# A change to a kernel

A Trainium2 kernel in raw Bass for eight cores. Each change is traced through the code before it is run; then its result is given, and at the end why.

## The inputs

From the reference program:

~~~python
kernel_name = 'mk_recurrent_d1_jaxref_r4_e6d03b'
_drawn_inputs = setup_inputs
def setup_inputs(seed: int=0):
    np.random.seed(seed)
    _w = jnp.asarray
    def _L0_attn_setup():
        import jax, jax.numpy as jnp
        import numpy as np
        B, S, D = (8, 512, 256)
        key = jax.random.key(seed)
        k1, k2, k3, k4 = jax.random.split(key, 4)
        x = jax.random.normal(k1, (B, S, D), dtype=jnp.float32)
        W0 = jax.random.normal(k2, (D, D), dtype=jnp.float32) / jnp.sqrt(jnp.float32(D))
        Wkv = jax.random.normal(k3, (2 * D, D), dtype=jnp.float32) / jnp.sqrt(jnp.float32(D))
        bkv = jax.random.normal(k4, (2 * D,), dtype=jnp.float32) * 0.01
        eta = jnp.float32(0.1)
        return {'x': x, 'W0': W0, 'Wkv': Wkv, 'bkv': bkv, 'eta': eta}
    _L0_attn_in = _L0_attn_setup()
    def _L0_ffn_setup():
        import jax, jax.numpy as jnp
        import numpy as np
        HIDDEN = 256
        NUM_EXPERTS = 16
        TOP_K = 6
        EPS = 1e-10
        key = jax.random.key(seed)
        k1, k2, k3, k4 = jax.random.split(key, 4)
        tokens = jax.random.normal(k1, (4, 512, HIDDEN), dtype=jnp.float32)
        bound = 1.0 / np.sqrt(HIDDEN)
        router_w = jax.random.uniform(k2, (NUM_EXPERTS, HIDDEN), jnp.float32, -bound, bound)
        router_b = jax.random.uniform(k3, (NUM_EXPERTS,), jnp.float32, -bound, bound)
        expert_w = jax.random.normal(k4, (NUM_EXPERTS, HIDDEN, HIDDEN), dtype=jnp.float32) / np.sqrt(HIDDEN)
        return {'tokens': tokens, 'router_w': router_w, 'router_b': router_b, 'expert_w': expert_w}
    _L0_ffn_in = _L0_ffn_setup()
    _d = {'L0_attn_x': _L0_attn_in['x'], 'L0_attn_W0': _L0_attn_in['W0'], 'L0_attn_Wkv': _L0_attn_in['Wkv'], 'L0_attn_bkv': _L0_attn_in['bkv'], 'L0_attn_eta': _L0_attn_in['eta'], 'L0_ffn_router_w': _L0_ffn_in['router_w'], 'L0_ffn_router_b': _L0_ffn_in['router_b'], 'L0_ffn_expert_w': _L0_ffn_in['expert_w']}
    _x0 = _d['L0_attn_x']
    _d['L0_attn_x'] = jax.random.normal(jax.random.fold_in(jax.random.key(seed), 1), (8, 1024, 256), dtype=_x0.dtype)
    del _x0
    return _d
def setup_inputs(seed=0):
    import zlib
    import numpy as np
    out = dict(_drawn_inputs(seed))
    spreads = {}
    factors = {'L0_attn_bkv': 200.0}
    for name, (base, spread) in spreads.items():
        noise = np.random.default_rng([zlib.crc32(name.encode()), seed]).standard_normal(out[name].shape)
        drawn = base * np.exp(spread * noise) if base else spread * noise
        out[name] = jnp.asarray(drawn.astype(out[name].dtype))
    for name, factor in factors.items():
        out[name] = (out[name] * factor).astype(out[name].dtype)
    return out
~~~

## The kernel

This version passes the check below. Parts that the changes do not touch are left out, as marked.

~~~python
import concourse.bass as bass
from concourse import mybir
from contextlib import ExitStack
FP32 = mybir.dt.float32
FP16 = mybir.dt.float16
INT32 = mybir.dt.int32
ALU = mybir.AluOpType
ACT = mybir.ActivationFunctionType
AX = mybir.AxisListType
P = 128
CORES = 8
BATCH, STEPS, D = 8, 1024, 256
COLS = D // CORES
CHUNKS = STEPS * BATCH // P
CHUNK_STEPS = P // BATCH
HALVES = D // P
EXPERTS, TOP_K = 16, 6
VR = COLS + EXPERTS
LN_EPS, EPS = 1e-5, 1e-10
X_SCALE = 256.0
W_TOP = 16384.0
EXPONENT = 0x7F800000
# ... lines 23 to 29 stand in the diff
GROUP_END = [b - 1 for _, b in GROUP_SPANS]
NORM_GROUPS = [(0, 2), (2, 8)] + [(n, n + 8) for n in range(8, CHUNKS, 8)]
NEWTON_STEPS = 3
EARLY_OPS = 3 * NEWTON_STEPS
# ... lines 34 to 54 stand in the diff
N2T = P - 16
FULL_M = 72
PIECES, AHEAD = 12, 4
def program(nc, x_in, state_in, expert_in, bias_in, out):
    ctx = ExitStack()
    with ctx:
        def sb(name, shape, dt=FP32):
            return ctx.enter_context(nc.sbuf_tensor(name, shape, dt))
        def pb(name, shape):
            return ctx.enter_context(nc.psum_tensor(name, shape, FP32))
        def sem(name):
            return ctx.enter_context(nc.semaphore(name))
# ... lines 67 to 76 left out
        ident = sb("ident", [P, P])
# ... lines 78 to 97 left out
        neg_mean = sb("neg_mean", [P, CHUNKS])
        shift = sb("shift", [P, CHUNKS])
# ... lines 100 to 107 stand in the diff
        prod4 = sb("prod4", [P, 2, 64])
        prod8 = sb("prod8", [P, 2, 32])
# ... lines 110 to 121 left out
        denom = sb("denom", [P, G_RING, GROUP])
        rdenom = sb("rdenom", [P, G_RING, GROUP])
        total = sb("total", [P, G_RING, GROUP])
        acc = sb("acc", [P, G_RING, GROUP])
        racc = sb("racc", [P, G_RING, GROUP])
# ... lines 127 to 133 stand in the diff
        z_sum = sb("z_sum", [P, CHUNKS, COLS])
        z = sb("z", [P, G_RING, GROUP, COLS])
        y = sb("y", [P, G_RING, GROUP, COLS])
        th = sb("th", [P, G_RING, GROUP, COLS])
# ... lines 138 to 146 left out
        e_bank = [pb(f"e_bank{n}", [P, EXPERTS, COLS]) for n in range(E_BANKS)]
        t_ps = t_bank[:, :, 0:P]
# ... lines 149 to 176 left out
        scale_step = sem("scale_step")
# ... lines 178 to 189 left out
        xt_ready = sem("xt_ready")
        lo_ready = sem("lo_ready")
# ... lines 192 to 205 left out
        s4_ready = sem("s4_ready")
# ... lines 207 to 214 left out
        step_ready = sem("step_ready")
# ... lines 216 to 224 stand in the diff
        marked = sem("marked")
# ... lines 226 to 230 left out
        gate_ready = sem("gate_ready")
# ... lines 232 to 247 left out
        def end(g):
# ... lines 249 to 259 stand in the diff
        @block.sync
        def _(sp):
# ... lines 262 to 270 left out
            sp.wait_ge(stored, 16 * GROUPS)
        @block.gpsimd
        def _(pool):
            nc.gpsimd.memset(ident[:], 0.0).then_inc(pool_blank, 1)
# ... lines 275 to 290 left out
            def scaled_weights(h):
                pool.wait_ge(scale_step, 7)
                wide = w_scale[:].unsqueeze(2).broadcast_to([P, EXPERTS, COLS])
                nc.gpsimd.tensor_tensor(w_sq[:, h], w_raw[:, h], wide, ALU.mult).then_inc(w_scaled, 1)
            def low_weights(h):
                pool.wait_ge(w_scaled, h + 1)
                pool.wait_ge(w_high, h + 1)
                nc.gpsimd.tensor_tensor(w_lo[:, h], w_sq[:, h], w_hi[:, h], ALU.subtract).then_inc(w_low, 1)
            def newton_step(n, i):
# ... lines 300 to 305 left out
                nc.gpsimd.tensor_tensor(squared[:, i, c], root[i][:, c], root[i][:, c], ALU.mult).then_inc(newton, 1)
                pool.wait_ge(newton, base + 1)
                nc.gpsimd.tensor_tensor(scaled[:, i, c], squared[:, i, c], neg_half_v[:, c],
                                        ALU.mult).then_inc(newton, 1)
# ... lines 310 to 313 left out
                nc.gpsimd.tensor_tensor(root[i + 1][:, c], root[i][:, c], correct[:, i, c],
                                        ALU.mult).then_inc(newton, 1)
                if i == NEWTON_STEPS - 1:
                    pool.wait_ge(newton, base + 4)
# ... lines 318 to 326 stand in the diff
                    pool.wait_ge(err_done, j - S_RING + 1)
# ... lines 328 to 349 stand in the diff
                                        prod[:, j % 3, half:].rearrange("p e c -> p (e c)"),
                                        ALU.add).then_inc(paired, 1)
            def quarters(j):
                pool.wait_ge(paired, j + 1)
                if j >= 3:
                    pool.wait_ge(summed, j - 2)
# ... lines 356 to 360 left out
            def shift_logits(g):
# ... lines 362 to 364 left out
                nc.gpsimd.tensor_tensor(shift_l[:, g % G_RING, 0:size(g)], logit[:, of(g), :],
                                        top[:, of(g), 0:1].broadcast_to([P, size(g), EXPERTS]),
                                        ALU.subtract).then_inc(shifted_l, 1)
            def unscaled_choice(g):
                pool.wait_ge(route[g % G_RING], ROUTE * (g // G_RING) + 1)
                if g >= G_RING:
                    pool.wait_ge(gate_ready, g - G_RING + 1)
                nc.gpsimd.tensor_tensor(sel_u[:, g % G_RING, 0:size(g)], sel[:, g % G_RING, 0:size(g)],
                                        unscale[:].unsqueeze(1).broadcast_to([P, size(g), EXPERTS]),
                                        ALU.mult).then_inc(sel_scaled, 1)
            def before_silu(g):
                pool.wait_ge(summed, end(g))
# ... lines 377 to 382 left out
            def readout(g):
                pool.wait_ge(err_ready, end(g))
                if g >= G_RING:
                    pool.wait_ge(sg_ready, g - G_RING + 1)
                nc.gpsimd.tensor_tensor(y[:, g % G_RING, 0:size(g)], err[:, of(g), :], value[:, of(g), :],
                                        ALU.add).then_inc(y_ready, 1)
            def product(g):
                r, n = g % G_RING, size(g)
                pool.wait_ge(silu_ready, g + 1)
                pool.wait_ge(y_ready, g + 1)
                if g >= G_RING:
                    pool.wait_ge(out_ready, g - G_RING + 1)
                nc.gpsimd.tensor_tensor(sg[:, r, 0:n], silu2[:, r, 0:n], y[:, r, 0:n], ALU.mult).then_inc(sg_ready, 1)
            def output(g):
                pool.wait_ge(sg_ready, g + 1)
                nc.gpsimd.tensor_tensor(result[:, of(g), :], sg[:, g % G_RING, 0:size(g)], x_all[:, of(g), 0:COLS],
                                        ALU.add).then_inc(out_ready, 1)
# ... lines 400 to 413 stand in the diff
                    shift_logits(g)
                if chunk(k + SQUARE):
# ... lines 416 to 429 stand in the diff
                        readout(g)
                for g in range(GROUPS):
                    if SILU_ITER[g] + 1 == k:
                        product(g)
# ... lines 434 to 462 stand in the diff
            output(G62)
        @block.scalar
        def _(act):
            act.dma_start(bias_eta[:], bias_in.broadcast_to([P, VR + 1])).then_inc(small_loaded, 16)
# ... lines 467 to 472 left out
            def normalize(j):
# ... lines 474 to 476 left out
                if j >= X_RING:
# ... lines 478 to 493 stand in the diff
                    act.wait_ge(mem_done, j - X_RING + 1)
                nc.scalar.activation(xt[:, j % X_RING], t_ps, ACT.Copy).then_inc(xt_ready, 1)
            def squares_out(j):
                act.wait_ge(sq_done, j + 1)
                if j >= 2:
                    act.wait_ge(p4_done, j - 1)
                nc.scalar.activation(m2[0:sq_w, j % 2, P:P + sq_w], n2_ps, ACT.Copy).then_inc(n2_ready, 1)
            def turned_squares_out(j):
                act.wait_ge(sq_turned, j + 1)
                nc.scalar.activation(m2[:, j % 2, 0:sq_w], m2_ps, ACT.Copy).then_inc(m2_ready, 1)
            def fourths_out(j):
# ... lines 505 to 507 left out
                nc.scalar.activation(m4[:, j % 2, 0:p4_w], p4_ps, ACT.Copy).then_inc(m4_ready, 1)
            def product4_out(j):
# ... lines 510 to 512 left out
                nc.scalar.activation(prod4[0:96, j % 2, :], prod4_ps[0:96, 32:96], ACT.Copy).then_inc(prod4_kept, 1)
            def eighths_out(j):
                act.wait_ge(prod8_done, j + 1)
                if j >= 2:
                    act.wait_ge(prod12_done, j - 1)
                nc.scalar.activation(prod8[0:64, j % 2, :], eighth_region(j)[0:64, 32:64], ACT.Copy).then_inc(eighths_ready, 1)
            def error_out(j):
                act.wait_ge(err_done, j + 1)
                nc.scalar.activation(err[:, j, :], err_ps, ACT.Copy).then_inc(err_ready, 1)
            def error_scaled(j):
# ... lines 523 to 525 left out
                nc.scalar.activation(err_scaled[:, j % 2, :], err_ps, ACT.Copy, scale=neg_g[:]).then_inc(step_ready, 1)
            def update(j):
                act.wait_ge(grad_done, j + 1)
                act.wait_ge(state_ready, j + 1)
                nc.scalar.activation(state, state_ps.rearrange("p (h c) -> p h c", h=HALVES),
                                     ACT.Copy).then_inc(state_ready, 1)
# ... lines 532 to 536 left out
            def tanh(g):
# ... lines 538 to 547 left out
            turned_high(0)
            turned_full(0)
            turned_high(1)
            turned_full(1)
# ... lines 552 to 581 stand in the diff
                if chunk(k + TURN):
                    turned_high(k + TURN)
                if chunk(k + SQUARE):
                    squares_out(k + SQUARE)
# ... lines 586 to 591 left out
                eighths_out(k + PROD4)
                if chunk(k + SQUARE):
                    fourths_out(k + SQUARE)
                for g in group_after(k, MARKED):
# ... lines 596 to 612 stand in the diff
            steps = [0]
# ... lines 614 to 617 left out
            def scaled_masks():
# ... lines 619 to 622 left out
                nc.vector.tensor_scalar(masks[:], masks[:], neg_g[:], None, ALU.mult).then_inc(masks_scaled, 1)
            def first_state():
                w0, w_value = state_raw[:, :, 0:COLS], state_raw[:, :, COLS:2 * COLS]
                nc.vector.tensor_scalar(state_vr[:, :, COLS:], state_raw[:, :, COLS:], 1.0 / X_SCALE, None,
                                        ALU.mult).then_inc(vr_ready, 1)
                link(nc.vector.tensor_tensor(w0, w0, w_value, ALU.subtract))
                nc.vector.tensor_scalar(state, w0, 1.0 / X_SCALE, None, ALU.mult).then_inc(state_ready, 1)
                nc.vector.tensor_scalar(signed_bias[:, 0:COLS], bias_eta[:, 0:COLS], -1.0, None,
                                        ALU.mult).then_inc(bias_ready, 1)
# ... lines 632 to 654 left out
            def weight_norms():
                dve.wait_ge(w_squared, 1)
                nc.vector.tensor_reduce(sq_part[:], w_sq[:].rearrange("p h e c -> p e h c"), AX.XY,
                                        ALU.add).then_inc(sq_ready, 1)
            def scale_op(m):
# ... lines 660 to 679 left out
            def high_weights(h):
                dve.wait_ge(scale_step, 7)
                wide = w_scale[:].unsqueeze(2).broadcast_to([P, EXPERTS, COLS])
                nc.vector.tensor_tensor(w_hi[:, h], w_raw[:, h], wide, ALU.mult).then_inc(w_high, 1)
            def statistics(j):
                dve.wait_ge(x_loaded[[a <= j < b for a, b in x_parts].index(True)], 16)
                if j >= 8:
                    dve.wait_ge(mv_ready, j - 7)
                nc.vector.bn_stats(stats[:, j % 8, :], x_all[:, j, :]).then_inc(stats_ready, 1)
            def mean_and_variance(j):
                dve.wait_ge(stats_ready, j + 1)
                nc.vector.bn_aggr(mv[:, j, :], stats[:, j % 8, :]).then_inc(mv_ready, 1)
            def guesses(n):
# ... lines 693 to 695 left out
                nc.vector.tensor_scalar(neg_half_v[:, c], mv[:, c, 1], LN_EPS, -0.5, ALU.add,
                                        ALU.mult).then_inc(guess_step, 1)
                nc.vector.tensor_scalar(neg_mean[:, c], mv[:, c, 0], -1.0, None, ALU.mult).then_inc(guess_step, 1)
# ... lines 699 to 704 left out
            def masked_gram(j):
# ... lines 706 to 711 left out
                nc.vector.tensor_tensor(m1[:, j % 2], gram_ps.unsqueeze(1).broadcast_to([P, 2, P]), masks[:],
                                        ALU.mult).then_inc(m1_ready, 1)
            def top_logits(j):
                dve.wait_ge(resid_ready, j + 1)
                nc.vector.max(top[:, j, :], logit[:, j, :]).then_inc(top_ready, 1)
            def second_factor(j):
                dve.wait_ge(p4s_done, j + 1)
                r = j % S_RING
                nc.vector.tensor_tensor(s0[0:112, r, 16:P], s0[0:112, r, 16:P], p4s_ps[0:112, :],
                                        ALU.add).then_inc(s2_ready, 1)
            def third_factor(j):
                dve.wait_ge(prod4_kept, j + 1)
                r = j % S_RING
                nc.vector.tensor_tensor(s0[0:96, r, 32:P], s0[0:96, r, 32:P], prod4_ps[0:96, :],
                                        ALU.add).then_inc(s4_ready, 1)
            def fourth_factor(j):
                dve.wait_ge(prod12_done, j + 1)
                r = j % S_RING
                nc.vector.tensor_tensor(s0[0:64, r, 64:P], s0[0:64, r, 64:P], eighth_region(j)[0:64, :],
                                        ALU.add).then_inc(s0_ready, 1)
            def residual(j):
                dve.wait_ge(mem_done, j + 1)
                if j == 0:
# ... lines 735 to 758 stand in the diff
            def mark(g):
                dve.wait_ge(top_ready, end(g))
                nc.vector.memset(top[:, of(g), TOP_K:8], LOWEST).then_inc(marked, 1)
# ... lines 762 to 768 left out
            def choose(g):
# ... lines 770 to 774 left out
                nc.vector.scalar_tensor_tensor(out=sel[:, r, 0:n], in0=rest[:, r, 0:n, 0:EXPERTS], scalar=LOWEST,
                                               in1=ex[:, r, 0:n], op0=ALU.is_equal, op1=ALU.mult).then_inc(route[g % G_RING], 1)
# ... lines 777 to 781 left out
            def denominator(g):
                r, n = g % G_RING, size(g)
                dve.wait_ge(route[g % G_RING], ROUTE * (g // G_RING) + 3)
                nc.vector.scalar_tensor_tensor(out=denom[:, r, 0:n], in0=ex_sum[:, r, 0:n], scalar=EPS,
                                               in1=sel_sum[:, r, 0:n], op0=ALU.mult, op1=ALU.add).then_inc(route[g % G_RING], 1)
# ... lines 787 to 790 left out
            def weights_total(g):
                r, n = g % G_RING, size(g)
                dve.wait_ge(route[g % G_RING], ROUTE * (g // G_RING) + 5)
                nc.vector.tensor_tensor(total[:, r, 0:n], sel_sum[:, r, 0:n], rdenom[:, r, 0:n],
                                        ALU.mult).then_inc(route[g % G_RING], 1)
            def guarded_total(g):
# ... lines 797 to 799 left out
                nc.vector.tensor_scalar(eps_term[:, of(g)], total[:, r, 0:n], 0.5 * EPS, None,
                                        ALU.mult).then_inc(eps_ready, 1)
            def one_over_total(g):
                r, n = g % G_RING, size(g)
                dve.wait_ge(route[g % G_RING], ROUTE * (g // G_RING) + 7)
                nc.vector.reciprocal(racc[:, r, 0:n], acc[:, r, 0:n]).then_inc(route[g % G_RING], 1)
            def gate_factor(g):
                r, n = g % G_RING, size(g)
                dve.wait_ge(route[g % G_RING], ROUTE * (g // G_RING) + 8)
                nc.vector.tensor_tensor(factor[:, r, 0:n], rdenom[:, r, 0:n], racc[:, r, 0:n],
                                        ALU.mult).then_inc(route[g % G_RING], 1)
            def gates(g):
                r, n = g % G_RING, size(g)
                dve.wait_ge(route[g % G_RING], ROUTE * (g // G_RING) + 9)
                dve.wait_ge(sel_scaled, g + 1)
                nc.vector.tensor_tensor(gate[:, of(g), :], sel_u[:, r, 0:n],
                                        factor[:, r, 0:n].unsqueeze(2).broadcast_to([P, n, EXPERTS]),
                                        ALU.mult).then_inc(gate_ready, 1)
            def silu(g):
                r, n = g % G_RING, size(g)
                dve.wait_ge(th_ready, g + 1)
                if g >= G_RING:
                    dve.wait_ge(sg_ready, g - G_RING + 1)
                nc.vector.scalar_tensor_tensor(out=silu2[:, r, 0:n], in0=th[:, r, 0:n], scalar=1.0, in1=z[:, r, 0:n],
                                               op0=ALU.add, op1=ALU.mult).then_inc(silu_ready, 1)
            def sum_before_silu(g):
                dve.wait_ge(summed, end(g))
# ... lines 827 to 833 left out
            mean_and_variance(0)
            mean_and_variance(1)
            guesses(0)
            for m in range(EARLY_OPS):
# ... lines 838 to 895 stand in the diff
                    silu(g)
                for g in routed:
                    both_sums(g)
# ... lines 899 to 904 stand in the diff
                    one_over_denominator(g)
                for j in fresh:
                    mean_and_variance(j)
                for g in routed:
                    weights_total(g)
                for j in fresh:
                    if j + 1 == NORM_GROUPS[NORM_GROUP_OF[j]][1]:
# ... lines 912 to 919 stand in the diff
                for g in routed:
                    one_over_total(g)
                for g in routed:
                    gate_factor(g)
                for j in range(CHUNKS):
                    if SUM_ITER[j] == k:
                        sum_experts(j)
# ... lines 927 to 968 stand in the diff
            def transposes(j):
                pe.wait_ge(xn_ready, j + 1)
                if j >= 1:
                    pe.wait_ge(xt_ready, 2 * j)
                for h in range(HALVES):
                    last = nc.tensor.transpose(t_bank[:, h, 0:P], xs[:, j % X_RING, h * P:(h + 1) * P], ident[:])
                last.then_inc(turned, 1)
# ... lines 976 to 981 stand in the diff
                nc.tensor.matmul(norm_ps, ones[:], sq_part[:], start=True, stop=True).then_inc(norm_done, 1)
            def gram(j):
                pe.wait_ge(xt_ready, 2 * (j + 1))
# ... lines 985 to 991 stand in the diff
                for h in range(HALVES):
                    last = nc.tensor.matmul(gram_ps, lo[:, h, :], hi[:, h, :], start=False, stop=(h == HALVES - 1))
                last.then_inc(gram_done, 1)
            def squares(j):
                pe.wait_ge(m1_ready, j + 1)
                if j >= 1:
                    pe.wait_ge(m4_ready, j)
                m, mt = m1[:, j % 2, 0, :], m1[:, j % 2, 1, :]
                nc.tensor.matmul(n2_ps, m[:, 0:sq_w], mt[:, 16:P], start=True, stop=True).then_inc(sq_done, 1)
            def turned_squares(j):
                pe.wait_ge(n2_ready, j + 1)
                nc.tensor.transpose(m2_ps, m2[0:sq_w, j % 2, N2T:N2T + P], ident[0:sq_w, 0:sq_w]).then_inc(sq_turned, 1)
# ... lines 1004 to 1007 left out
            def fourth_sum(j):
                pe.wait_ge(first_ready, j + 1)
                if j >= 1:
                    pe.wait_ge(s4_ready, j)
# ... lines 1012 to 1014 left out
            def product4(j):
                pe.wait_ge(m4_ready, j + 1)
                pe.wait_ge(s2_ready, j + 1)
                nc.tensor.matmul(prod4_ps[0:96, :], m4[:, j % 2, 0:96], s0[:, j % S_RING, 32:P], start=True,
# ... lines 1019 to 1027 stand in the diff
                nc.tensor.matmul(eighth_region(j)[0:FULL_M, :], m4[0:96, j % 2, 0:FULL_M], prod4[0:96, j % 2, :], start=True,
                                 stop=True).then_inc(prod8_done, 1)
# ... lines 1030 to 1033 left out
            def memory_half(j, h):
# ... lines 1035 to 1055 left out
            def experts(j, piece):
                part, side = divmod(piece, 2)
                if piece == 0 and j == 0:
                    pe.wait_ge(scale_step, 7)
                    pe.wait_ge(w_high, HALVES)
# ... lines 1061 to 1068 stand in the diff
                ins = nc.tensor.matmul(bank[:, own, :], x, w[:, own, :], start=(piece == 0), stop=(piece == PIECES - 1),
                                       skip_group_check=True)
                if piece == PIECES - 1:
                    ins.then_inc(experts_done, 1)
            def begin_state():
                pe.wait_ge(state_ready, 1)
# ... lines 1075 to 1087 stand in the diff
            turned_squares(0)
# ... lines 1089 to 1126 stand in the diff
                beside(1)
                product4(k + PROD4)
                beside(2)
                errors(k)
                beside(3)
                if chunk(k + TURN):
# ... lines 1133 to 1138 stand in the diff
                gradient_half(k, 1)
                beside(6)
                if chunk(k + SQUARE):
                    turned_squares(k + SQUARE)
# ... lines 1143 to 1150 left out
                if chunk(k + SQUARE):
                    fourth_sum(k + SQUARE)
                beside(10)
# ... lines 1154 to 1167 stand in the diff
    import concourse.bacc as bacc
    from concourse.bass_utils import run_bass_kernel_spmd
# ... lines 1170 to 1180 left out
    for core in range(CORES):
# ... lines 1182 to 1184 left out
        experts = turned(expert_w[:, :, own], core, 1)
# ... lines 1186 to 1199 left out
~~~

## The check

Each version is built for the chip and then run in the instruction-level simulator with its race detector on. The run must end, and the outputs must be finite and agree with the reference within bounds. A version can fail by a data race, a semaphore race, a deadlock, NaN or inf, wrong values, a read of memory that it has not written, or a refusal by the build. The simulator fills memory that was never written with NaN and refuses most reads of bytes that still belong to an earlier tile. The race detector takes semaphore waits and drains, with what follows from them, as order. Queue order serves between TensorE's matmuls and transposes, except in the row-tile case below; on another engine it does not order a compute instruction's write after an earlier compute instruction's read, whatever the distance. It also counts as data races, when nothing orders them, two engines on one PSUM bank and 32-partition quadrant, reads included; two matmuls from different row tiles of one tiling mode into one bank and quadrant; and two Pool instructions in which different Q7 cores both read or both write the same 16 partitions, the cores being counted from each operand's start partition. A wait on an engine's compute instruction covers its earlier compute instructions. Most reads of SBUF or PSUM bytes last written under another tensor's name are refused, padding included.

## Change 1, to the kernel above

~~~diff
--- before.py
+++ after.py
@@ -23,7 +23,7 @@
 MAGIC = 0x5F3759DF
 LOWEST = -3.4028234663852886e38
 GROUP = 4
-PAIRS = 48
+PAIRS = 60
 GROUP_SPANS = [(n, n + GROUP) for n in range(0, PAIRS, GROUP)] + [(n, n + 2) for n in range(PAIRS, CHUNKS, 2)]
 GROUPS = len(GROUP_SPANS)
 GROUP_OF = [g for g, (a, b) in enumerate(GROUP_SPANS) for _ in range(a, b)]
@@ -34,21 +34,17 @@
 EARLY_NORMS = 2
 NORM_GROUP_OF = [n for n, (a, b) in enumerate(NORM_GROUPS) for _ in range(a, b)]
 NORM, TURN, GRAM, SQUARE, PROD4 = 5, 4, 3, 2, 1
-EXPERT_ITER = [j + (j < CHUNKS - 1) for j in range(CHUNKS)]
 MARKED, CHOSEN, GATES = 1, 2, 3
-GATE_ITER = [max(GROUP_END[GROUP_OF[j]] + GATES, j + (GROUP + GATES - 1 if j < PAIRS - GROUP else
-                                                      GATES + 2 if j < PAIRS else GATES + 1))
-             for j in range(CHUNKS)]
-DIRECT = CHUNKS - 2
-QUARTERED = CHUNKS - 6
+EXPERT_LAG, GATE_LAG = 5, 6
+GATE_ITER = [j + GATE_LAG for j in range(CHUNKS)]
+DIRECT = CHUNKS - 1
 SUM_ITER = [GATE_ITER[j] + (j < DIRECT) for j in range(CHUNKS)]
 SILU_ITER = [SUM_ITER[j] + 1 for j in GROUP_END]
-BESIDE = [CHUNKS - 5, CHUNKS - 3]
 LAST_ITER = CHUNKS - 1
-OUT_ITER = [n + 2 if n + 2 < LAST_ITER or n + 1 >= LAST_ITER else n + 1 for n in SILU_ITER]
-STATS_ITER = [0 if j < 14 else 1 if j < 16 else j // GROUP * GROUP - 14 + j % GROUP // 2 for j in range(CHUNKS)]
+OUT_ITER = [n + 2 for n in SILU_ITER]
+STATS_ITER = [-1 if j < 8 else 0 if j < 14 else 1 if j < 16 else j // GROUP * GROUP - 14 + j % GROUP // 2 for j in range(CHUNKS)]
 X_RING = 8
-Z_RING = 10
+T_RING = 10
 S_RING = 6
 G_RING = 3
 E_BANKS = 2
@@ -100,8 +96,8 @@
         rstd = root[3]
         xs = sb("xs", [P, X_RING, D])
         xt = sb("xt", [P, X_RING, HALVES, P])
-        xt_hi = sb("xt_hi", [P, X_RING, HALVES, P], FP16)
-        xt_lo = sb("xt_lo", [P, X_RING, HALVES, P], FP16)
+        xt_hi = sb("xt_hi", [P, T_RING, HALVES, P], FP16)
+        xt_lo = sb("xt_lo", [P, T_RING, HALVES, P], FP16)
         m1 = sb("m1", [P, 2, 2, P])
         m2 = sb("m2", [P, 2, 2 * P])
         m4 = sb("m4", [P, 2, P])
@@ -127,7 +123,6 @@
         factor = sb("factor", [P, G_RING, GROUP])
         eps_term = sb("eps_term", [P, CHUNKS])
         gate = sb("gate", [P, CHUNKS, EXPERTS])
-        z_raw = sb("z_raw", [P, Z_RING, EXPERTS, COLS])
         prod = sb("prod", [P, 3, EXPERTS, COLS])
         pair = sb("pair", [P, 3, EXPERTS // 2, COLS])
         quad = sb("quad", [P, 3, EXPERTS // 4, COLS])
@@ -216,9 +211,7 @@
         grad_done = sem("grad_done")
         state_ready = sem("state_ready")
         experts_done = sem("experts_done")
-        experts_ready = sem("experts_ready")
         gated = sem("gated")
-        gated_beside = sem("gated_beside")
         paired = sem("paired")
         quartered = sem("quartered")
         summed = sem("summed")
@@ -249,11 +242,7 @@
             return GROUP_SPANS[g][1]
         def chunk(j):
             return 0 <= j < CHUNKS
-        G56, G58, G60, G62 = range(GROUPS - 4, GROUPS)
-        def gated_by_vector(j):
-            return j + 1 - sum(n <= j for n in BESIDE)
-        def experts_at(k):
-            return [j for j in range(CHUNKS) if EXPERT_ITER[j] == k]
+        G52, G56, G60, G62 = range(GROUPS - 4, GROUPS)
         def group_after(k, lag):
             return [g for g in range(GROUPS) if GROUP_END[g] + lag == k]
         block = ctx.enter_context(nc.Block())
@@ -318,9 +307,9 @@
                     nc.gpsimd.tensor_tensor(shift[:, c], neg_mean[:, c], rstd[:, c], ALU.mult).then_inc(shift_ready, 1)
             def low_part(j):
                 pool.wait_ge(xt_ready, 2 * (j + 1))
-                r = j % X_RING
-                nc.gpsimd.tensor_tensor(xt_lo[:, r].rearrange("p h t -> p (h t)"), xt[:, r].rearrange("p h t -> p (h t)"),
-                                        xt_hi[:, r].rearrange("p h t -> p (h t)"), ALU.subtract).then_inc(lo_ready, 1)
+                r, t = j % X_RING, j % T_RING
+                nc.gpsimd.tensor_tensor(xt_lo[:, t].rearrange("p h t -> p (h t)"), xt[:, r].rearrange("p h t -> p (h t)"),
+                                        xt_hi[:, t].rearrange("p h t -> p (h t)"), ALU.subtract).then_inc(lo_ready, 1)
             def first_factor(j):
                 pool.wait_ge(m1_ready, j + 1)
                 if j >= S_RING:
@@ -328,22 +317,10 @@
                 nc.gpsimd.affine_select(out=s0[:, j % S_RING, :], in_=m1[:, j % 2, 1, :], compare_op=ALU.not_equal,
                                         fill=1.0, base=0, pattern=[[-1, P]],
                                         channel_multiplier=1).then_inc(first_ready, 1)
-            def gate_beside(j):
-                pool.wait_ge(experts_ready, j + 1)
-                pool.wait_ge(gate_ready, GROUP_OF[j] + 1)
-                pool.wait_ge(paired, j - 2)
-                nc.gpsimd.tensor_tensor(prod[:, j % 3], z_raw[:, j % Z_RING],
-                                        gate[:, j, :].unsqueeze(2).broadcast_to([P, EXPERTS, COLS]),
-                                        ALU.mult).then_inc(gated_beside, 1)
             def pairs(j):
-                if j in BESIDE:
-                    pool.wait_ge(gated_beside, BESIDE.index(j) + 1)
-                else:
-                    pool.wait_ge(gated, gated_by_vector(j))
-                if 3 <= j < QUARTERED + 3:
+                pool.wait_ge(gated, j + 1)
+                if j >= 3:
                     pool.wait_ge(quartered, j - 2)
-                if j >= QUARTERED + 3:
-                    pool.wait_ge(summed, j - 2)
                 half = EXPERTS // 2
                 nc.gpsimd.tensor_tensor(pair[:, j % 3].rearrange("p e c -> p (e c)"),
                                         prod[:, j % 3, 0:half].rearrange("p e c -> p (e c)"),
@@ -400,14 +377,10 @@
             low_part(0)
             low_part(1)
             first_factor(0)
-            scaled_weights(0)
             first_factor(1)
-            scaled_weights(1)
             low_part(2)
-            low_weights(0)
             first_factor(2)
             low_part(3)
-            low_weights(1)
             low_part(4)
             for k in range(1, LAST_ITER):
                 for g in group_after(k, MARKED):
@@ -416,14 +389,12 @@
                     first_factor(k + SQUARE)
                 for g in group_after(k, CHOSEN):
                     unscaled_choice(g)
-                for j in range(DIRECT):
-                    if GATE_ITER[j] == k:
-                        pairs(j)
+                if chunk(k - GATE_LAG):
+                    pairs(k - GATE_LAG)
                 if chunk(k + TURN):
                     low_part(k + TURN)
-                for j in range(QUARTERED):
-                    if GATE_ITER[j] == k:
-                        quarters(j)
+                if chunk(k - GATE_LAG):
+                    quarters(k - GATE_LAG)
                 for g in range(GROUPS):
                     if SILU_ITER[g] == k:
                         before_silu(g)
@@ -434,29 +405,42 @@
                 for g in range(GROUPS):
                     if OUT_ITER[g] == k:
                         output(g)
+                if k == 3:
+                    scaled_weights(0)
+                    scaled_weights(1)
+                if k == 4:
+                    low_weights(0)
+                    low_weights(1)
                 for n in range(EARLY_NORMS, len(NORM_GROUPS)):
                     for i in range(NEWTON_STEPS):
                         if STATS_ITER[NORM_GROUPS[n][1] - 1] + (i if n > EARLY_NORMS else 1) == k:
                             newton_step(n, i)
-            gate_beside(CHUNKS - 5)
             unscaled_choice(G60)
+            pairs(CHUNKS - 7)
+            quarters(CHUNKS - 7)
             shift_logits(G62)
+            before_silu(G52)
+            readout(G52)
+            pairs(CHUNKS - 6)
+            quarters(CHUNKS - 6)
+            unscaled_choice(G62)
+            product(G52)
             pairs(CHUNKS - 5)
+            quarters(CHUNKS - 5)
+            output(G52)
+            readout(G56)
+            pairs(CHUNKS - 4)
+            quarters(CHUNKS - 4)
             before_silu(G56)
-            readout(G56)
-            unscaled_choice(G62)
-            pairs(CHUNKS - 4)
-            gate_beside(CHUNKS - 3)
-            before_silu(G58)
-            readout(G58)
+            readout(G60)
             pairs(CHUNKS - 3)
+            quarters(CHUNKS - 3)
             product(G56)
             output(G56)
-            readout(G60)
             readout(G62)
             before_silu(G60)
-            product(G58)
-            output(G58)
+            pairs(CHUNKS - 2)
+            quarters(CHUNKS - 2)
             product(G60)
             output(G60)
             product(G62)
@@ -478,16 +462,11 @@
                     act.wait_ge(grad_done, j - X_RING + 1)
                 nc.scalar.activation(xs[:, j % X_RING, :], x_all[:, j, :], ACT.Identity, bias=shift[:, j:j + 1],
                                      scale=rstd[:, j:j + 1]).then_inc(xn_ready, 1)
-            def experts_out(j):
-                act.wait_ge(experts_done, j + 1)
-                if j >= Z_RING:
-                    act.wait_ge(gated, j - Z_RING + 1)
-                nc.scalar.activation(z_raw[:, j % Z_RING], e_bank[j % E_BANKS][:], ACT.Copy).then_inc(experts_ready, 1)
             def turned_high(j):
                 act.wait_ge(turned, j + 1)
-                if j >= X_RING:
-                    act.wait_ge(experts_done, j - X_RING + 1)
-                nc.scalar.activation(xt_hi[:, j % X_RING], t_ps, ACT.Copy).then_inc(xt_ready, 1)
+                if j >= T_RING:
+                    act.wait_ge(experts_done, j - T_RING + 1)
+                nc.scalar.activation(xt_hi[:, j % T_RING], t_ps, ACT.Copy).then_inc(xt_ready, 1)
             def turned_full(j):
                 act.wait_ge(turned, j + 1)
                 if j >= X_RING:
@@ -552,30 +531,30 @@
             act.wait_ge(zeros_ready, 5)
             squares_out(0)
             turned_squares_out(0)
+            normalize(2)
+            squares_out(1)
             fourths_out(0)
-            squares_out(1)
+            turned_high(2)
+            turned_squares_out(1)
             product4_out(0)
-            turned_squares_out(1)
-            normalize(2)
+            turned_full(2)
             eighths_out(0)
             fourths_out(1)
-            turned_high(2)
-            turned_full(2)
             normalize(3)
             product4_out(1)
             error_scaled(0)
+            turned_high(3)
+            eighths_out(1)
             error_out(0)
-            eighths_out(1)
+            squares_out(2)
             update(0)
-            turned_high(3)
             turned_full(3)
-            squares_out(2)
             turned_squares_out(2)
             normalize(4)
-            normalize(5)
             fourths_out(2)
             turned_high(4)
             turned_full(4)
+            normalize(5)
             for k in range(1, LAST_ITER):
                 product4_out(k + PROD4)
                 error_scaled(k)
@@ -596,17 +575,12 @@
                     exponent(g)
                 if chunk(k + NORM):
                     normalize(k + NORM)
-                for j in experts_at(k):
-                    experts_out(j)
                 for g in range(GROUPS):
                     if SILU_ITER[g] == k:
                         tanh(g)
             error_out(CHUNKS - 1)
             exponent(G62)
-            experts_out(CHUNKS - 2)
-            tanh(G56)
-            experts_out(CHUNKS - 1)
-            for g in (G58, G60, G62):
+            for g in (G52, G56, G60, G62):
                 tanh(g)
         @block.vector
         def _(dve):
@@ -735,24 +709,19 @@
                     dve.wait_ge(bias_ready, 2)
                 nc.vector.tensor_tensor(rvl[:, j, 0:COLS + VR], mem_ps, signed_bias[:], ALU.add).then_inc(resid_ready, 1)
             def gate_experts(j):
-                dve.wait_ge(experts_ready, j + 1)
+                dve.wait_ge(experts_done, j + 1)
                 dve.wait_ge(gate_ready, GROUP_OF[j] + 1)
-                if 3 <= j < DIRECT + 3:
+                if j >= 3:
                     dve.wait_ge(paired, j - 2)
-                if j >= DIRECT + 3:
-                    dve.wait_ge(summed, j - 2)
-                nc.vector.tensor_tensor(prod[:, j % 3], z_raw[:, j % Z_RING],
+                nc.vector.tensor_tensor(prod[:, j % 3], e_bank[j % E_BANKS][:],
                                         gate[:, j, :].unsqueeze(2).broadcast_to([P, EXPERTS, COLS]),
                                         ALU.mult).then_inc(gated, 1)
             def sum_experts(j):
-                if j < QUARTERED:
+                if j < DIRECT:
                     dve.wait_ge(quartered, j + 1)
                     terms = quad[:, j % 3]
-                elif j < DIRECT:
-                    dve.wait_ge(paired, j + 1)
-                    terms = pair[:, j % 3]
                 else:
-                    dve.wait_ge(gated, gated_by_vector(j))
+                    dve.wait_ge(gated, j + 1)
                     terms = prod[:, j % 3]
                 nc.vector.tensor_reduce(z_sum[:, j, :], terms.rearrange("p e c -> p c e"), AX.X,
                                         ALU.add).then_inc(summed, 1)
@@ -838,58 +807,50 @@
                 newton_op(0, m)
             scaled_deviations(0)
             scaled_masks()
-            weight_norms()
             for j in range(2, 8):
                 statistics(j)
-                if j >= 4:
-                    scale_op(j - 4)
-            masked_gram(0)
             for j in range(2, 8):
                 mean_and_variance(j)
-                if j >= 5:
-                    scale_op(j - 1)
             guesses(1)
             for m in range(EARLY_OPS):
                 newton_op(1, m)
-                if m == 3:
-                    masked_gram(1)
-                if m == 6:
-                    second_factor(0)
+                if m == 0:
+                    masked_gram(0)
             scaled_deviations(1)
+            masked_gram(1)
+            first_state()
+            second_factor(0)
+            statistics(8)
             third_factor(0)
-            first_state()
-            high_weights(0)
-            fourth_factor(0)
             second_factor(1)
             residual(0)
-            high_weights(1)
+            fourth_factor(0)
+            masked_gram(2)
             third_factor(1)
-            statistics(8)
-            masked_gram(2)
             top_logits(0)
-            for j in range(9, 12):
+            for j in range(9, 11):
                 statistics(j)
-            for j in range(8, 12):
+            fourth_factor(1)
+            for j in range(11, 14):
+                statistics(j)
+            for j in range(8, 14):
                 mean_and_variance(j)
-            for j in range(12, 14):
-                statistics(j)
-                mean_and_variance(j)
-            masked_gram(3)
             for k in range(1, LAST_ITER):
                 routed, finished = group_after(k, CHOSEN), [g for g in range(GROUPS) if SILU_ITER[g] + 1 == k]
                 fresh = [j for j in range(CHUNKS) if STATS_ITER[j] == k]
                 if chunk(k - 1 + SQUARE):
                     second_factor(k - 1 + SQUARE)
-                if chunk(k - 1 + PROD4):
+                if k > 1:
                     fourth_factor(k - 1 + PROD4)
+                if chunk(k + SQUARE):
+                    masked_gram(k + SQUARE)
                 residual(k)
                 for g in group_after(k, MARKED):
                     mark(g)
                 for g in routed:
                     choose(g)
-                for j in range(CHUNKS):
-                    if GATE_ITER[j] == k:
-                        gate_experts(j)
+                if chunk(k - GATE_LAG):
+                    gate_experts(k - GATE_LAG)
                 if chunk(k + PROD4):
                     third_factor(k + PROD4)
                 for g in finished:
@@ -899,6 +860,14 @@
                 top_logits(k)
                 for g in routed:
                     denominator(g)
+                if k == 1:
+                    weight_norms()
+                if k == 2:
+                    for m in range(7):
+                        scale_op(m)
+                if k == 3:
+                    high_weights(0)
+                    high_weights(1)
                 for j in fresh:
                     statistics(j)
                 for g in routed:
@@ -912,8 +881,6 @@
                         guesses(NORM_GROUP_OF[j])
                 for g in routed:
                     guarded_total(g)
-                if chunk(k + GRAM):
-                    masked_gram(k + GRAM)
                 for g in group_after(k, MARKED):
                     for j in range(*GROUP_SPANS[g]):
                         replace(j)
@@ -927,42 +894,48 @@
                 for g in routed:
                     gates(g)
             choose(G60)
-            sum_experts(CHUNKS - 6)
+            fourth_factor(CHUNKS - 1)
             both_sums(G60)
-            fourth_factor(CHUNKS - 1)
+            residual(CHUNKS - 1)
             denominator(G60)
-            residual(CHUNKS - 1)
+            sum_experts(CHUNKS - 8)
             one_over_denominator(G60)
+            top_logits(CHUNKS - 1)
             weights_total(G60)
-            top_logits(CHUNKS - 1)
+            mark(G62)
             guarded_total(G60)
-            mark(G62)
-            one_over_total(G60)
             replace(CHUNKS - 2)
             replace(CHUNKS - 1)
+            gate_experts(CHUNKS - 7)
+            one_over_total(G60)
             gate_factor(G60)
             choose(G62)
             gates(G60)
             both_sums(G62)
-            gate_experts(CHUNKS - 4)
+            gate_experts(CHUNKS - 6)
+            sum_experts(CHUNKS - 7)
             denominator(G62)
-            sum_experts(CHUNKS - 5)
             one_over_denominator(G62)
-            silu(G56)
             weights_total(G62)
             guarded_total(G62)
+            one_over_total(G62)
+            gate_experts(CHUNKS - 5)
+            gate_factor(G62)
+            silu(G52)
+            sum_experts(CHUNKS - 6)
+            gates(G62)
+            gate_experts(CHUNKS - 4)
+            sum_experts(CHUNKS - 5)
+            gate_experts(CHUNKS - 3)
             sum_experts(CHUNKS - 4)
-            one_over_total(G62)
-            gate_factor(G62)
-            gates(G62)
             gate_experts(CHUNKS - 2)
-            silu(G58)
+            silu(G56)
+            sum_experts(CHUNKS - 3)
             gate_experts(CHUNKS - 1)
-            sum_experts(CHUNKS - 3)
+            silu(G60)
             sum_experts(CHUNKS - 2)
             sum_experts(CHUNKS - 1)
             sum_before_silu(G62)
-            silu(G60)
             silu(G62)
         @block.tensor
         def _(pe):
@@ -976,6 +949,9 @@
             def keep_warm(n):
                 for _ in range(n):
                     nc.tensor.matmul(e_bank[0][:, 0:4, :], ident[:], ident[:], start=True, stop=True)
+            def fill():
+                words = ident[:].bitcast(FP16)
+                nc.tensor.matmul(e_bank[0][:, 0:4, :], words[:, 0:P], words[:, 0:P], start=True, stop=True)
             def norms():
                 pe.wait_ge(zeros_ready, 5)
                 pe.wait_ge(sq_ready, 1)
@@ -985,7 +961,7 @@
                 pe.wait_ge(lo_ready, j + 1)
                 if j >= 1:
                     pe.wait_ge(m1_ready, j)
-                hi, lo = xt_hi[:, j % X_RING], xt_lo[:, j % X_RING]
+                hi, lo = xt_hi[:, j % T_RING], xt_lo[:, j % T_RING]
                 for h in range(HALVES):
                     nc.tensor.matmul(gram_ps, hi[:, h, :], hi[:, h, :], start=(h == 0), stop=False)
                     nc.tensor.matmul(gram_ps, hi[:, h, :], lo[:, h, :], start=False, stop=False)
@@ -1019,9 +995,7 @@
                                  stop=True).then_inc(prod4_done, 1)
             def product8(j):
                 pe.wait_ge(prod4_kept, j + 1)
-                if j < 2:
-                    pe.wait_ge(scale_step, 1)
-                else:
+                if j >= 2:
                     pe.wait_ge(xt_ready, 2 * min(j - PROD4 + TURN + 1, CHUNKS))
                 if j >= 1:
                     pe.wait_ge(s0_ready, j)
@@ -1061,8 +1035,8 @@
                 if piece == 8 and j == 0:
                     pe.wait_ge(w_low, HALVES)
                 if piece == 0 and j >= E_BANKS:
-                    pe.wait_ge(experts_ready, j - E_BANKS + 1)
-                hi, lo, bank = xt_hi[:, j % X_RING], xt_lo[:, j % X_RING], e_bank[j % E_BANKS]
+                    pe.wait_ge(gated, j - E_BANKS + 1)
+                hi, lo, bank = xt_hi[:, j % T_RING], xt_lo[:, j % T_RING], e_bank[j % E_BANKS]
                 x, w = ((hi[:, 0, :], w_hi[:, 0]), (hi[:, 1, :], w_hi[:, 1]), (lo[:, 0, :], w_hi[:, 0]),
                         (lo[:, 1, :], w_hi[:, 1]), (hi[:, 0, :], w_lo[:, 0]), (hi[:, 1, :], w_lo[:, 1]))[part]
                 own = slice(side * EXPERTS // 2, (side + 1) * EXPERTS // 2)
@@ -1075,13 +1049,13 @@
                 nc.tensor.matmul(state_ps.rearrange("p (h c) -> p h c", h=HALVES), ident[:], state, start=True,
                                  stop=False, skip_group_check=True)
             pe.wait_ge(ident_ready, 1)
-            keep_warm(12)
+            keep_warm(34)
             transposes(0)
             keep_warm(3)
             transposes(1)
-            norms()
+            keep_warm(2)
             gram(0)
-            keep_warm(5)
+            keep_warm(2)
             squares(0)
             gram(1)
             keep_warm(1)
@@ -1089,38 +1063,45 @@
             keep_warm(1)
             fourth_power(0)
             fourth_sum(0)
-            keep_warm(2)
             squares(1)
+            keep_warm(1)
+            transposes(2)
             product4(0)
             turned_squares(1)
+            keep_warm(1)
             product8(0)
+            memory_half(0, 0)
+            memory_half(0, 1)
             fourth_power(1)
             fourth_sum(1)
-            transposes(2)
             product12(0)
-            memory_half(0, 0)
-            memory_half(0, 1)
+            begin_state()
+            gram(2)
             product4(1)
-            begin_state()
             errors(0)
+            keep_warm(1)
+            transposes(3)
             product8(1)
-            gram(2)
+            squares(2)
+            keep_warm(1)
             gradient_half(0, 0)
             gradient_half(0, 1)
-            transposes(3)
             product12(1)
-            squares(2)
             turned_squares(2)
+            keep_warm(1)
             gram(3)
             fourth_power(2)
             fourth_sum(2)
+            keep_warm(1)
             transposes(4)
-            for piece in range(AHEAD):
-                experts(0, piece)
             for k in range(1, LAST_ITER):
                 def beside(n, k=k):
                     piece = AHEAD + n
-                    experts(k - 1 + piece // PIECES, piece % PIECES)
+                    j = k - EXPERT_LAG + piece // PIECES
+                    if j < 0:
+                        fill()
+                    else:
+                        experts(j, piece % PIECES)
                 memory_half(k, 0)
                 beside(0)
                 memory_half(k, 1)
@@ -1133,6 +1114,8 @@
                     transposes(k + TURN)
                 if chunk(k + SQUARE):
                     squares(k + SQUARE)
+                if k == 2:
+                    norms()
                 beside(4)
                 gradient_half(k, 0)
                 beside(5)
@@ -1154,14 +1137,16 @@
                 product12(k + PROD4)
                 beside(11)
             memory_half(CHUNKS - 1, 0)
+            experts(CHUNKS - 6, 4)
             memory_half(CHUNKS - 1, 1)
-            for piece in range(AHEAD, 8):
-                experts(CHUNKS - 2, piece)
+            experts(CHUNKS - 6, 5)
+            experts(CHUNKS - 6, 6)
             errors(CHUNKS - 1)
-            for piece in range(8, PIECES):
-                experts(CHUNKS - 2, piece)
-            for piece in range(PIECES):
-                experts(CHUNKS - 1, piece)
+            for piece in range(7, PIECES):
+                experts(CHUNKS - 6, piece)
+            for j in range(CHUNKS - 5, CHUNKS):
+                for piece in range(PIECES):
+                    experts(j, piece)
 def kernel(L0_attn_x, L0_attn_W0, L0_attn_Wkv, L0_attn_bkv, L0_attn_eta, L0_ffn_router_w, L0_ffn_router_b,
            L0_ffn_expert_w):
     import numpy as np
~~~

### Trace

1. The hunks in diff order.
 - Constants: PAIRS 60, GATE_LAG 6, EXPERT_LAG 5, DIRECT 63, STATS_ITER; T_RING 10 replaces Z_RING.
 - xt_hi and xt_lo get ten slots. z_raw, experts_ready, gated_beside and the helpers are removed; the last groups are renamed G52, G56, G60, G62.
 - Pool: low_part uses two ring indices; gate_beside goes; pairs and quarters run for every j below 63; the weight work moves to k = 3 and 4; the tail is new.
 - ACT: experts_out goes; turned_high uses T_RING; the preamble and tail are reordered.
 - DVE: gate_experts reads e_bank directly; the preamble, loop and tail are reordered; weight_norms, scale_op and high_weights move to k = 1, 2 and 3.
 - PE: fill is added; product8 loses its scale_step wait; experts wait on gated; norms moves to k = 2; the preamble, `beside` and tail are reordered.

2. Counts. CHUNKS = 64 and LAST_ITER = 63, so the loop runs k = 1..62. GROUP_SPANS gives 15 fours and 2 pairs, GROUPS = 17; G52..G62 are 13..16. gate_experts covers j = 0..56 in the loop and 57..63 in the tail. sum_experts covers 0..55, then 56..63. pairs and quarters cover 0..56, then 57..62; chunk 63 sums prod directly. Each index occurs once.

3. PE experts: piece = 4 + n, j = k - 5 + piece // 12. At k = 1..3 every j is negative and fill runs. At k = 4, n = 8 starts experts(0, 0). At k = 62, chunk 57 ends and pieces 0..3 of chunk 58 run; the tail does 58 from piece 4 and then 59..63. Complete.

4. Can PE write an e_bank while DVE reads it? Piece 0 of j waits `pe.wait_ge(gated, j - E_BANKS + 1)`, which is the finish of gate_experts(j - 2), the last reader of that bank. Chunk j - 1 sits in the other bank. fill touches e_bank[0] only before experts(0, 0) starts it afresh. The operands are legal too: gate_experts has a single PSUM input, the one that the Trainium skill's PSUM page allows a VectorE instruction.

5. Ring of ten. turned_high(k + 4) waits experts_done k - 5, so experts(k - 6) has finished, and PE completes that one in iteration k - 1. low_part(j) overwrites xt_lo slot j % 10 after xt_ready 2(j + 1), which follows that same ACT wait. Covered.

6. Weights. weight_norms at DVE k = 1 feeds norms at PE k = 2; scale_op 0..6 follow at DVE k = 2. norms comes after squares(4), whose masked_gram(4) stands early in DVE k = 2, so no cycle forms there. high_weights at k = 3 and low_weights at k = 4 precede the waits in experts(0). The bank of norm_ps is defined in lines left out.

7. The ACT preamble, in its new order: squares_out(0), turned_squares_out(0), normalize(2), squares_out(1), fourths_out(0), turned_high(2), turned_squares_out(1), product4_out(0). Formerly fourths_out(0) came before squares_out(1). Does anything require that former order?
 - `squares_out(1)` begins with `act.wait_ge(sq_done, j + 1)`, that is sq_done >= 2.
 - sq_done is incremented by `squares(j)`, once per chunk: `start=True, stop=True).then_inc(sq_done, 1)`. squares(0) gives 1; the second increment is squares(1).

8. PE side: squares(0), gram(1), a warm matmul, turned_squares(0), a warm matmul, fourth_power(0), fourth_sum(0), squares(1). squares(1) has `pe.wait_ge(m1_ready, j + 1)`, value 2, met by masked_gram(1) on DVE. It also has `if j >= 1: pe.wait_ge(m4_ready, j)`, so m4_ready >= 1.

9. Who raises m4_ready to 1? The printed increment is in fourths_out: `nc.scalar.activation(m4[:, j % 2, 0:p4_w], p4_ps, ACT.Copy).then_inc(m4_ready, 1)`. fourths_out(0) is that first increment, and product4(0) waiting `m4_ready, j + 1` agrees with one per chunk from zero. In the new order fourths_out(0) stands behind squares_out(1) on ACT. ACT's queue is strict FIFO according to the Trainium skill's PSUM page, and its waits sit in that stream.

10. The circle: ACT holds at squares_out(1) for sq_done 2; PE holds at squares(1) for m4_ready 1; the increment of m4_ready lies behind the held ACT wait. Could some other instruction supply either count? turned_squares increments sq_turned and fourth_sum's follow-ups use p4 names. The zero fills count on zeros_ready. Nothing printed offers a substitute, and an extra m4_ready increment would let product4 run a chunk early.

11. Is the same order harmless elsewhere? In the preamble squares_out(2) follows fourths_out(1), and squares(2) wants m4_ready 2: that is met. In the loop, squares(k + 2) wants m4_ready k + 2, from fourths_out(k + 1) in ACT's preceding iteration; also met. Only the pair (1, 0) is inverted.

12. The tail, briefly. Pool's product(G52) waits silu(G52), which sits on DVE before gates(G62); gates(G62) needs unscaled_choice(G62), which Pool issues before product(G52). before_silu(G60) waits summed 62, whose quarters(61) is earlier on Pool. These close.

13. Before the stop, do the earlier instructions reach any race? keep_warm writes e_bank[0] with no reader yet. transposes(2), which the new order puts before product4(0), stands behind squares(1) and is not reached. product8 without its scale_step wait is also not reached.

14. Weighing: the inversion in step 7 depends on no timing. PE, ACT and then DVE and Pool should stop in the preamble, ahead of the first loop iteration, with sq_done at 1 and m4_ready at 0. The forecast is a deadlock.

Verdict before the run: it deadlocks (chance of passing: 3 in 100).

### Result

The version deadlocked.

~~~text
DeadlockException: Deadlock detected!
simulate(): machine quiescent with 24 timeline(s) still parked — deadlock:
  core 0 I-126: parked on SemWait { wait: SyncWait { sync_type: semaphore, id: 136, ant_name: Some("xt_ready"), wait_mode: sem_ge_imm, wait_value: Some(6), wait_reg: None }, receive_overhead_ns: 35 }
  core 0 I-1453: parked on SemWait { wait: SyncWait { sync_type: semaphore, id: 142, ant_name: Some("sq_done"), wait_mode: sem_ge_imm, wait_value: Some(2), wait_reg: None }, receive_overhead_ns: 8 }
  core 0 I-3531: parked on SemWait { wait: SyncWait { sync_type: semaphore, id: 151, ant_name: Some("prod4_kept"), wait_mode: sem_ge_imm, wait_value: Some(1), wait_reg: None }, receive_overhead_ns: 7 }
[cut]
~~~

## Trying a fix

Steps 7 to 10 found this fault. The message's sq_done wait for 2 is squares_out(1) on ACT; xt_ready at 6 fits low_part(2), and prod4_kept at 1 fits third_factor(0), both downstream of it. The list is cut before any m4_ready wait. A repair must put fourths_out(0) ahead of squares_out(1).

~~~diff
--- before.py
+++ after.py
@@ -533,6 +533,6 @@
             turned_squares_out(0)
             normalize(2)
+            fourths_out(0)
             squares_out(1)
-            fourths_out(0)
             turned_high(2)
             turned_squares_out(1)
~~~

fourths_out(0) needs only what PE issues before squares(1), so m4_ready reaches 1, squares(1) runs and sq_done reaches 2. The following preamble calls, walked on all engines, close without another circle. The count of calls is unchanged. The risk lies behind the stop: product8 without its scale_step wait, norms at k == 2 and the banks of eighth_region and norm_ps rest on left-out lines. The old order suggests they are safe, so a pass is more likely than not. Chance of passing: 77 in 100.

The patched version failed with a data race.

~~~text
RaceCondition: Single-core race (core 0)
READ(s0) without proper synchronization with prior op WRITE(s0) which is DVE instruction #65, but this READ is only synchronized with DVE instructions through #64.
Prior Instruction I-3544 : DVE TensorTensor wait:S[prod4_kept]>=2 out=[dt.float32@s0_set+160:[[768, 96], [1, 96]]] in=[dt.float32@s0_set+160:[[768, 96], [1, 96]], dt.float32@factor_bank_set+112:[[512, 96], [1, 96]]] op=AluOpType.add  update:S[s4_ready]++1
Current Instruction I-3554 : DVE TensorTensor wait:S[prod12_done]>=2 out=[dt.float32@s0_set+192:[[768, 64], [1, 64]]] in=[dt.float32@s0_set+192:[[768, 64], [1, 64]], dt.float32@e_bank1_set:[[512, 64], [1, 64]]] op=AluOpType.add  update:S[s0_ready]++1
~~~

### A second try, on top of the first

The first fault is gone: the preamble now runs as far as fourth_factor(1), and a race that the deadlock hid shows. The prior write is third_factor(1) into s0, DVE #65, which raises s4_ready to 2; the current read is fourth_factor(1), whose prod12_done wait of 2 covers DVE only through #64. Before change 1, second_factor(2) stood between them: it waits p4s_done 3, and fourth_sum(2) waits s4_ready 2. Change 1 moved fourth_factor(1) into the preamble, ahead of second_factor(2), and so cut that chain. fourth_factor(0) keeps it through second_factor(1). fourth_factor(CHUNKS - 1) has no later second_factor and now precedes both_sums(G60), so it rests on unprinted waits. A repair must order fourth_factor(j) after third_factor(j); a wait on s4_ready inside the function serves all chunks.

~~~diff
--- before.py
+++ after.py
@@ -701,4 +701,5 @@
             def fourth_factor(j):
                 dve.wait_ge(prod12_done, j + 1)
+                dve.wait_ge(s4_ready, j + 1)
                 r = j % S_RING
                 nc.vector.tensor_tensor(s0[0:64, r, 64:P], s0[0:64, r, 64:P], eighth_region(j)[0:64, :],
~~~

third_factor(j) stands before fourth_factor(j) on DVE for every j and raises s4_ready once per chunk, so the wait for j + 1 is always met and adds no circle. It orders both the read and the rewrite of s0. The message places the early eighth region in e_bank1, which keep_warm and fill never write. What remains is a race in the reordered loop or tail that the stop has hidden, mostly behind waits in left-out lines; a pass is likelier. Chance of passing: 77 in 100.

The patched version passed the check.

The first patched run gets past the deadlock with the swap alone, and the last shows that the wait on s4_ready removes the race; the patched version was not run on a chip. The patch cures both faults and gives up only the inverted pair. Only chunk 1 was shown to need the wait, and only by the check: `top_logits(0)`, `statistics(9)` and `statistics(10)` stand between `third_factor(1)` and `fourth_factor(1)` on DVE, so whether a chip would read stale bytes there is not shown. Moving `fourth_factor(1)` back behind `second_factor(2)` would be another repair for that chunk (not run). That `fourths_out(0)` "needs only what PE issues before squares(1)" was guessed at left-out lines.

## Why change 1 failed

The deciding rule comes from the code's waits and the in-order queue of ACT: a wait must not stand ahead of the increment that its own producer needs. In the passing kernel `fourths_out(0)` preceded `squares_out(1)`, so nothing held back the increment of m4_ready that squares(1) waits for. A chip would hang too (not run). The Trainium skill's hang page lists unsatisfiable semaphore waits as a cause.

The second fault has its own rule, the check's: on DVE order comes from waits and drains, with what follows from them, and the queue alone does not make an instruction's result safe for a later one to read. A call moved ahead of another call loses whatever order that call's wait had carried for it.

The trace in hindsight. Steps 7 to 10 decided it and hold, and the first try, which only swapped the two ACT calls, confirms that order as the cause, since the deadlock was gone. The trace missed the second fault: it never asked what orders `fourth_factor(1)` after `third_factor(1)` once it stands in the preamble, and step 13 looked for races only before the stop. Step 14's stop in the preamble also fits the Pool wait for xt_ready 6. Step 10's remarks on other sources of the counts, and step 9's reading of `fourths_out`, rest partly on left-out lines. Step 6 leaves the bank of norm_ps open; the patched version keeps `norms()` at k = 2 and passed.

To carry over. When a hand-written preamble is reordered on an in-order engine, check for each moved wait that the increments its producer needs are not now queued behind it, following the producer's own waits across the other engine's order. Check too that each moved call keeps the waits that ordered it after its own engine's earlier writes.
